# A change to a kernel

A Trainium2 kernel in raw Bass. Each change is traced through the code before it is run; then its result is given, and at the end why.

## The inputs

From the reference program:

~~~python
kernel_name = 'mk_adj_resnorm_d4_adj_256_a24c0c'
~~~

The reference program's inputs, by name, type and shape:

~~~text
x: float32 [4096, 256]
adj: int32 [4096, 4096]
L0_gnn_W: float32 [4, 256, 64]
L0_gnn_a: float32 [4, 128, 1]
L1_gnn_W: float32 [256, 256]
L1_gnn_a1: float32 [64]
L1_gnn_a2: float32 [64]
L2_gnn_W: float32 [256, 256]
L2_gnn_a_src: float32 [256, 1]
L2_gnn_a_dst: float32 [256, 1]
L2_gnn_W_bcdt: float32 [256, 384]
L2_gnn_b_bcdt: float32 [384]
L2_gnn_abp_w: float32 [128, 256]
L2_gnn_abp_b: float32 [256]
L2_gnn_cp_w: float32 [128, 1]
L2_gnn_cp_b: float32 [1]
L2_gnn_W_hz: float32 [256, 1024]
L2_gnn_b_hz: float32 [1024]
L2_gnn_out_w: float32 [512, 256]
L2_gnn_out_b: float32 [256]
L2_gnn_fe1_w: float32 [256, 512]
L2_gnn_fe1_b: float32 [512]
L2_gnn_fe_ln_g: float32 [512]
L2_gnn_fe_ln_b: float32 [512]
L2_gnn_fe2_w: float32 [512, 256]
L2_gnn_fe2_b: float32 [256]
L2_gnn_A: float32 [128]
L2_gnn_D: float32 [1]
L2_gnn_g1_w: float32 [512, 512]
L2_gnn_g1_b: float32 [512]
L2_gnn_g_ln_g: float32 [512]
L2_gnn_g_ln_b: float32 [512]
L2_gnn_g2_w: float32 [512, 256]
L2_gnn_g2_b: float32 [256]
L2_gnn_ln_g: float32 [256]
L2_gnn_ln_b: float32 [256]
L3_gnn_W: float32 [256, 256]
L3_gnn_b: float32 [256]
L3_gnn_a: float32 [256, 1]
~~~

## The kernel

This version passes the check below. Parts that the changes do not touch are left out, as marked.

~~~python
from contextlib import ExitStack
import concourse.bass as bass
from concourse import mybir
ds = bass.ds
ALU = mybir.AluOpType
ACT = mybir.ActivationFunctionType
AX = mybir.AxisListType
RMAX = bass.bass_isa.ReduceOp.max
F32 = mybir.dt.float32
BF16 = mybir.dt.bfloat16
FP8 = mybir.dt.float8e4
U8 = mybir.dt.uint8
U32 = mybir.dt.uint32
I32 = mybir.dt.int32
P = 128
N = 4096
F = 256
T = N // P
QT = 4
QUADS = T // QT
H = 4
D = F // H
C = D + 1
PARTS = 3
KW = PARTS * C
GT = 4
GI = GT * P
NG = N // GI
BITS = 8
Q = T // BITS
WORDS = GI // 4
ONE = 0x40404040
BIG = 2.0 ** 60
SLOPES = (0.01, 0.2, 0.2)
EPS = 1e-5
CHUNK = 8
FIRST_CHUNKS = T // CHUNK
POOL_CHUNKS = {0: 3, 1: 3, 2: 3, 3: 1}
UNITS = NG * BITS
PACKED_FIRST = QUADS
PACKING = (T - PACKED_FIRST) // GT
DI = 512
SD = 128
ET = 2
EI = ET * P
EG = T // ET
CREDIT = 2
NORM_LINKS = {1: 4, 2: 2, 3: 1, 4: 2}
def values_before(l):
    return sum(POOL_CHUNKS[m] + (H - 1) * NG for m in range(l))
class Chain:
    def __init__(self, sem):
        self.sem, self.start, self.local, self.base = sem, 0, 0, 0
    def enter(self, i, per):
        self.base, self.per, self.local = self.start + i * per, per, 0
    def settle(self):
        self.start += self.local
        self.base, self.local = self.start, 0
    def leave(self, trips):
        assert self.local == self.per, (self.local, self.per)
        self.start += trips * self.per
        self.base, self.local = self.start, 0
    def next(self):
        self.local += 1
        return self.base + self.local
def gnn_kernel(nc, A, out, last_layer=3):
    with ExitStack() as ctx:
        def sb(name, shape, dt=F32):
            return ctx.enter_context(nc.sbuf_tensor(name, shape, dt))
        def sem(name):
            return ctx.enter_context(nc.semaphore(name))
# ... lines 72 to 94 left out
        sums = sb("sums", [P, 2, GT, 2, C])
# ... lines 96 to 119 left out
            def __init__(self, view):
                self.view, self.at = view, 0
            def take(self, *shape):
                n = 1
                for d in shape:
                    n *= d
                piece = self.view[:, self.at:self.at + n]
                self.at += n
                assert self.at <= self.view.shape[1]
                names = "abc"[:len(shape)]
                if len(shape) == 1:
                    return piece
                return piece.rearrange(f"p ({' '.join(names)}) -> p {' '.join(names)}", **dict(zip(names, shape)))
# ... lines 133 to 161 left out
        attn_dram = nc.dram_tensor("attn_dram", [N, F], F32)[:, :]
        bank = [ctx.enter_context(nc.psum_tensor(f"bank{i}", [P, 512], F32)) for i in range(8)]
        src_dram = [nc.dram_tensor(f"src_dram{l}", [H * T, P], F32)[:, :] for l in range(3)]
# ... lines 165 to 200 left out
        s_sums = sem("sums_made")
# ... lines 202 to 213 left out
        E.out_ps, E.hs2, E.parts = sem("e_out_in_psum"), sem("e_hs2_made"), sem("e_parts_made")
        def wide_count(i, old):
            return i * (2 * ET) - (ET if old else 0)
        def T_count(i, n):
            return i * (3 * ET) - (2 - n) * ET
        E.wide_ps, E.var, E.rstd, E.norm = (sem(n) for n in ("e_wide_in_psum", "e_wide_var", "e_wide_rstd",
                                                             "e_wide_normed"))
# ... lines 221 to 227 left out
        SUMS = NG * H + 1
        @block.sync
        def _(sp):
            def load_vector(dst, src):
                sp.dma_start(dst, src.partition_broadcast(P)).then_inc(s_w, 16)
            def load_weights(l):
# ... lines 234 to 248 left out
                elif l == 2:
                    load_vector(avec[:, 0, :], A["L2_gnn_a_src"][:, 0])
                    load_vector(avec[:, 1, :], A["L2_gnn_a_dst"][:, 0])
                else:
                    load_vector(avec[:, 0, :], A["L3_gnn_a"][:, 0])
                    load_vector(bvec[:, :], A["L3_gnn_b"])
            def load_adj(t):
                for half in range(2):
                    sp.wait_ge(s_adjbf, t * 2 + (half - 1))
                    sp.dma_start(adj_in[:, half, :], A["adj"][ds(t * P, P), half * 2048:(half + 1) * 2048])\
                        .then_inc(s_adj[half], 16)
            def score_rows(l):
                sp.wait_ge(s_src, l + 1)
                sp.dma_start(src_dram[l], srcT[:, :]).then_inc(s_srcst, 16)
                sp.wait_ge(s_srcst, 16 * (l + 1))
                flat = src_dram[l].rearrange("a b -> (a b)")
                def load(slot, grp):
                    sp.dma_start(srow[:, slot, :], flat[ds(grp * GI, GI)].partition_broadcast(P))\
                        .then_inc(s_srow[slot], 16)
                def load_next(gg, slot):
                    sp.wait_ge(s_above, (gg * 2 + (l * H * NG + slot - 1)) * BITS)
                    load(slot, gg * 2 + slot)
                first = 0
                if l == 0:
                    load(0, 0)
                    load(1, 1)
                    with sp.Fori(0, PACKING // 2) as gg:
                        for slot in range(2):
                            for i in range(GT):
                                load_adj(gg * (2 * GT) + (PACKED_FIRST + slot * GT + i))
                            load_next(gg + 1, slot)
                    first = 1 + PACKING // 2
                with sp.Fori(first, H * NG // 2) as gg:
                    for slot in range(2):
                        load_next(gg, slot)
            def dense2():
                def store(begin, end):
                    sp.dma_start(attn_dram[:, begin:end].rearrange("(t p) f -> p t f", p=P),
                                 attn2[:, :, begin:end]).then_inc(E.stored, 16)
                def load(*matrices):
                    for name, m in matrices:
                        sp.dma_start(m, A[f"L2_gnn_{name}"].rearrange("(k p) f -> p k f", p=P))\
                            .then_inc(E.weights, 16)
# ... lines 292 to 307 left out
                for name, r in row.items():
                    src = A[f"L2_gnn_{name}"]
                    src = src[:, 0] if name == "cp_w" else src
                    sp.dma_start(r, src.partition_broadcast(P)).then_inc(E.rows, 16)
                def load_attention(g):
                    sp.dma_start(hatt, attn_dram[ds(g * EI, EI), :].rearrange("(t p) f -> p t f", p=P))\
                        .then_inc(E.hatt, 16)
                load_attention(0)
                with sp.Fori(1, EG) as g:
                    sp.wait_ge(E.T_ps, g * (3 * ET) - 2 * ET + ET)
                    sp.wait_ge(E.parts, g)
                    load_attention(g)
            sp.dma_start(x[:, :, :], A["x"].rearrange("(t p) f -> p t f", p=P)).then_inc(s_x, 16)
            load_weights(0)
            for half in range(2):
                sp.dma_start(adj_in[:, half, :], A["adj"][0:P, half * 2048:(half + 1) * 2048])\
                    .then_inc(s_adj[half], 16)
            with sp.Fori(1, PACKED_FIRST) as t:
                load_adj(t)
            for l in range(4):
# ... lines 328 to 341 left out
        loaded_weights = [16 * 10, 16 * 19, 16 * 22, 16 * 25]
        def value_parts(eng, chain, vtmp, kind, j0, n, p, slot):
            big, rest = vtmp[:, 0, 0:n, :], vtmp[:, 1, 0:n, :]
            e = emul[:, kind, ds(p, 1), ds(j0, n)].rearrange("p a n -> p n a")
            part = [values[:, slot, ds(j0, n), kind * KW + i * C:kind * KW + (i + 1) * C] for i in range(PARTS)]
            eng.tensor_copy(big[:, :, D:C], e)
            eng.tensor_tensor(big[:, :, 0:D], h[:, ds(j0, n), ds(p * D, D)],
# ... lines 349 to 359 left out
            eng.nop(nofuse=True)
            return eng.tensor_tensor(part[2], rest, part[1], ALU.subtract)
        VALUE_LINKS = 4
        @block.gpsimd
        def _(pool):
            chain = Chain(s_pool)
            pool.memset(exponents[:, 1:1 + GT], -1.0)
            for i, signal in enumerate((s_quot, s_quot)):
                pool.memset(credits[:, i:i + 1], 0.0).then_inc(signal, 1)
# ... lines 369 to 375 left out
            for k in range(BITS):
                last = pool.tensor_scalar(powers[:, k, :], ident[:, :], float(2 ** k), None, ALU.mult)
            last.then_inc(s_const, 1)
            chain.settle()
            def make_rstd(l, q):
                pool.wait_ge(s_var, q + ((l - 1) * QUADS + 1))
                pool.nop(nofuse=True)
                pool.tensor_scalar(lnst[:, :, 8:9], lnst[:, :, 7:8], EPS, None, ALU.add).then_inc(s_pool, 1)
                pool.wait_ge(s_pool, chain.next())
                pool.tensor_tensor(lnst[:, :, 9:10], lnst[:, :, 8:9],
                                   minus_half.unsqueeze(2).to_broadcast([P, QT, 1]), ALU.pow)\
                    .then_inc(s_rstd, 1)
            def rstd_of_quads(l):
                with pool.Fori(0, QUADS) as q:
                    chain.enter(q, 1)
                    make_rstd(l, q)
                chain.leave(QUADS)
            def stage_x():
                pool.wait_ge(s_x, 16)
                with pool.Fori(0, QUADS) as q:
                    pool.wait_ge(s_xtps, q * 2 + 1)
                    pool.nop(nofuse=True)
                    pool.tensor_copy(xs, x[:, ds(q * QT, QT), :]).then_inc(s_xmade, QT)
            def global_max(l):
                n = H if l < 3 else 1
                pool.wait_ge(s_pmax, l + 1)
                pool.partition_all_reduce(smax[:, 1, 0:n], smax[:, 0, 0:n], P, RMAX).then_inc(s_max, 1)
            def first_values(l):
                if l < 3:
                    pool.wait_ge(s_exps, l + 1)
                else:
                    pool.wait_ge(s_emul, 1)
                with pool.Fori(0, POOL_CHUNKS[l]) as c:
                    chain.enter(c, VALUE_LINKS)
                    value_parts(pool, chain, vtmp_pool, 0, c * CHUNK, CHUNK, 0, 0).then_inc(s_vals, 1)
                chain.leave(POOL_CHUNKS[l])
            def quotient(l, p, g, par):
                target = attn2 if l == 2 else h
                pool.wait_ge(s_sums, p * NG + g + (l * SUMS + 3))
                pool.nop(nofuse=True)
                dst = target[:, ds(g * GT, GT), ds(p * D, D)]
                if l < 3:
                    c = [cmul[:, s, ds(p, 1), ds(g * GT, GT)].rearrange("p a n -> p n a")
                         .to_broadcast([P, GT, C]) for s in range(2)]
                    pool.tensor_tensor(quot[:, 0], sums[:, par, :, 0, :], c[0], ALU.mult)
                    pool.tensor_tensor(quot[:, 1], sums[:, par, :, 1, :], c[1], ALU.mult)\
                        .then_inc(s_pool, 1)
                    pool.wait_ge(s_pool, chain.next())
# ... lines 424 to 431 left out
                    pool.nop(nofuse=True)
                else:
                    total, inverse = sums[:, par, :, 0, :], quot[:, 1, :, 0:1]
                    pool.tensor_scalar(quot[:, 0, :, 0:1], total[:, :, D:C],
                                       2e-38, None, ALU.max).then_inc(s_pool, 1)
                    pool.wait_ge(s_pool, chain.next())
                    pool.nop(nofuse=True)
# ... lines 439 to 442 left out
                done = pool.tensor_tensor(dst, total[:, :, 0:D],
                                          inverse.to_broadcast([P, GT, D]), ALU.mult)
                done.then_inc(s_quot, 1)
            def attention(l):
                kinds = 2 if l < 3 else 1
                per_group = VALUE_LINKS * kinds + (3 if l < 3 else 2)
                for p in range(H if l < 3 else H - 1):
                    links = per_group - (0 if p < H - 1 else VALUE_LINKS * kinds)
                    if p < H - 1:
                        pool.wait_ge(s_unit, p * UNITS + (CREDIT + l * H * UNITS))
                    with pool.Fori(0, NG // 2) as gg:
                        for par in range(2):
                            g = gg * 2 + par
                            chain.enter(g, links)
                            if p < H - 1:
                                for kind in range(kinds):
                                    made = value_parts(pool, chain, vtmp_pool, kind, g * GT, GT, p + 1, 1 - p % 2)
                                made.then_inc(s_vals, 1)
                            quotient(l, p, g, par)
                    chain.leave(NG)
                if l < 3:
                    return
                quotient(3, H - 1, 0, 0)
                quotient(3, H - 1, 1, 1)
                make_rstd(4, 0)
                chain.settle()
                with pool.Fori(1, NG // 2) as gg:
                    chain.enter(gg - 1, 2 * (2 + 1))
                    for par in range(2):
                        quotient(3, H - 1, gg * 2 + par, par)
                        make_rstd(4, gg * 2 + (par - 1))
                chain.leave(NG // 2 - 1)
                make_rstd(4, QUADS - 1)
                chain.settle()
            def rstd(stats, waits, at, signal):
                pool.wait_ge(waits, at)
                pool.nop(nofuse=True)
                pool.tensor_scalar(stats[:, 8:9], stats[:, 7:8], EPS, None, ALU.add).then_inc(s_pool, 1)
                pool.wait_ge(s_pool, chain.next())
                pool.nop(nofuse=True)
                pool.tensor_tensor(stats[:, 9:10], stats[:, 8:9], minus_half, ALU.pow).then_inc(signal, 1)
            def dense2():
                pool.wait_ge(E.stored, 32)
                pool.wait_ge(E.rows, 16 * (4 + len(row)))
                def scale_wide(at, tiles, gain, shift):
                    for t in range(ET):
                        pool.wait_ge(E.norm, at + (t + 1))
                        pool.tensor_tensor(tiles[:, t, :], tiles[:, t, :], row[gain], ALU.mult).then_inc(s_pool, 1)
                        pool.wait_ge(s_pool, chain.next())
                        pool.tensor_tensor(tiles[:, t, :], tiles[:, t, :], row[shift], ALU.add).then_inc(E.lin, 1)
                def step(i, new, old):
# ... lines 494 to 501 left out
                    if old:
                        pool.wait_ge(E.hatt, i * 16)
                        pool.wait_ge(E.henh, i)
                        pool.tensor_tensor(fused, hatt, hs2, ALU.subtract)
                        pool.tensor_tensor(base, henh, hs2, ALU.add).then_inc(E.parts, 1)
                        pool.wait_ge(E.gate, i)
                        pool.nop(nofuse=True)
# ... lines 509 to 515 left out
                        for t in range(ET):
# ... lines 517 to 525 left out
                            pool.tensor_tensor(xt, xt, fused[:, t:t + 1, :], ALU.add).then_inc(E.x, 1)
                step(0, True, False)
                chain.settle()
                with pool.Fori(1, EG) as i:
                    chain.enter(i - 1, 2 * ET + 2 * ET + 2 + 3 * ET)
                    step(i, True, True)
                chain.leave(EG - 1)
                step(EG, False, True)
                chain.settle()
            for l in range(last_layer + 1):
                if l == 3:
                    dense2()
                if l > 0:
                    rstd_of_quads(l)
                else:
                    stage_x()
                global_max(l)
# ... lines 543 to 549 left out
        def _(act):
            def dense(l, q):
                for half in range(2):
                    act.wait_ge(s_xtps, q * 2 + (l * 2 * QUADS + half + 2))
                    act.activation(xT[:, 2 * half:2 * half + 2].rearrange("p t k n -> p (t k n)"), bank[half][:, :],
                                   ACT.Copy).then_inc(s_xt, 1)
                if l > 0:
# ... lines 557 to 565 left out
            def tanh_rows(q):
                act.wait_ge(s_tanhin, q + 1)
                for i in range(QT):
                    last = act.activation(ex[:, i, :], low[:, i, :], ACT.Tanh,
                                          accum_out=scores[:, 0, ds(q * QT + i, 1)])
                last.then_inc(s_tanh, 1)
            def elu_exp(q):
                act.wait_ge(s_elumin, q + 1)
                act.activation(ex, low, ACT.Exp).then_inc(s_eluexp, 1)
            def stats(l):
                if l < 3:
                    act.wait_ge(s_srcps, l + 1)
                    act.activation(srcT[:, :], bank[4][:, 0:P], ACT.Copy).then_inc(s_src, 1)
                act.wait_ge(s_shift, l + 1)
                e, c = (m[:, :, :, :].rearrange("p k h t -> p k (h t)") for m in (emul, cmul))
                if l < 3:
                    act.activation(e[:, 1], e[:, 0], ACT.Exp, scale=SLOPES[l])
                    act.activation(e[:, 0], e[:, 0], ACT.Exp)
                    act.activation(c, c, ACT.Exp).then_inc(s_exps, 1)
                else:
                    act.activation(emul[:, 0, 0, :], emul[:, 0, 0, :], ACT.Exp).then_inc(s_exps, 1)
            def attention(l):
                with act.Fori(0, H // 2) as pp:
                    for slot in range(2):
                        p = pp * 2 + slot
                        act.activation(kpass[:, slot:slot + 1, :], kscores[:, ds(p, 1), :], ACT.Copy)\
                            .then_inc(s_kpass, 1)
                        act.wait_ge(s_kpass, p + (l * H + 1))
                        act.nop(nofuse=True)
                        with act.Fori(0, NG // 2) as gg:
                            for par in range(2):
                                act.wait_ge(s_srow[par], (p * (NG // 2) + gg + (l * H * NG // 2 + 1)) * 16)
                                act.nop(nofuse=True)
                                for k in range(BITS):
                                    act.wait_ge(s_sides, (p * NG + gg * 2) * BITS
                                                + (l * H * UNITS + par * BITS + k - 1 + CREDIT))
                                    act.nop(nofuse=True)
                                    for q in range(Q):
                                        last = act.activation(
                                            above[:, k % 2, q, :], srow[:, par, :], ACT.Relu, scale=BIG,
                                            bias=kpass[:, slot, q * BITS + k:q * BITS + k + 1], saturate=False)
                                    last.then_inc(s_above, 1)
            def dense2():
                act.wait_ge(E.ready, 1)
                def copy_T(at, scale):
                    for t in range(ET):
                        act.wait_ge(E.T_ps, at + (t + 1))
                        act.activation(wideT[:, t].rearrange("p k n -> p (k n)"), bank[(7, 5)[t]][:, :],
                                       ACT.Copy, scale=scale).then_inc(E.T, 1)
                def tanhs(at, out_tiles, tiles):
                    for t in range(ET):
                        act.wait_ge(E.lin, at + (t + 1))
                        act.activation(out_tiles[t], tiles[:, t, :], ACT.Tanh, scale=0.5).then_inc(E.tanh, 1)
                def gates(i, b):
                    act.wait_ge(E.hz_ps, i * 4 + b + 1)
                    if b >= 2:
                        act.wait_ge(E.uT, i * 4 + (b - 1))
                    act.activation(h_part[:, b % 2, :], bank[1 + b % 2][:, 0:EI], ACT.Identity,
                                   bias=c_hz[:, b:b + 1])
                    act.activation(z_part[:, b % 2, :], bank[1 + b % 2][:, EI:2 * EI], ACT.Identity,
                                   bias=c_hz[:, 4 + b:5 + b])
                    act.activation(z_tanh[:, b % 2, :], bank[1 + b % 2][:, EI:2 * EI], ACT.Tanh, scale=0.5,
                                   bias=c_hz_half[:, b:b + 1]).then_inc(E.z_tanh, 1)
                def step(i, new, old):
# ... lines 630 to 659 left out
                    if old:
                        act.wait_ge(E.gate_in, i)
                        act.activation(gate, gate, ACT.Tanh, scale=0.5).then_inc(E.gate, 1)
                step(0, True, False)
                with act.Fori(1, EG) as i:
                    step(i, True, True)
                step(EG, False, True)
            for l in range(last_layer + 1):
                if l == 3:
                    dense2()
                if l == 1:
# ... lines 671 to 674 left out
                    dense(l, QUADS - 1)
                elif l == 3:
                    dense(l, 0)
                    with act.Fori(1, QUADS) as q:
                        tanh_rows(q - 1)
                        dense(l, q)
                    tanh_rows(QUADS - 1)
                else:
                    with act.Fori(0, QUADS) as q:
                        dense(l, q)
# ... lines 685 to 693 left out
        def _(pe):
            def dense(l, q):
                for half in range(2):
                    for i in (2 * half, 2 * half + 1):
                        pe.wait_ge(s_xmade, q * QT + (l * T + i + 1))
                        for k in range(2):
                            last = pe.transpose(bank[half][:, (i % 2 * 2 + k) * P:(i % 2 * 2 + k + 1) * P],
                                                xs[:, i, k * P:(k + 1) * P], ident[:, :])
                    last.then_inc(s_xtps, 1)
                pe.wait_ge(s_h, q * QT + (l * T + 1))
                width = F + 2 * H if l < 3 else F
                for i in range(QT):
                    pe.wait_ge(s_xt, q * 2 + (l * 2 * QUADS + i // 2 + 1))
# ... lines 707 to 710 left out
            def pack(t):
                for half in range(2):
                    pe.wait_ge(s_adjbf, t * 2 + half + 1)
                    pe.wait_ge(s_packed, t * 2 + (half + 1))
                    pe.nop(nofuse=True)
                    for q in range(2):
                        for k in range(BITS):
                            j = q * BITS + k
                            last = pe.matmul(bank[6 + half][:, q * P:(q + 1) * P],
                                             adj_bf[:, half, j * P:(j + 1) * P], powers[:, k, :],
                                             start=(k == 0), stop=(k == BITS - 1))
                    last.then_inc(s_packmm, 1)
            def src_rows(l):
                pe.wait_ge(s_h, T * (l + 1) + 1)
                pe.transpose(bank[4][:, 0:P], scores[:, 0:H, :].rearrange("p h t -> p (h t)"), ident[:, :])\
                    .then_inc(s_srcps, 1)
            def group(l, slot, par, at, packing=None):
                for k in range(BITS):
                    pe.wait_ge(s_sides, at * BITS + (l * H * UNITS + k + 1 + CREDIT))
                    pe.nop(nofuse=True)
                    for q in range(Q):
                        v = values[:, slot, q * BITS + k, :]
                        first, final = (k == 0 and q == 0), (k == BITS - 1 and q == Q - 1)
                        for it in range(GT):
                            acc = bank[GT * par + it]
                            rows = slice(it * P, (it + 1) * P)
                            if l < 3:
                                pe.matmul(acc[:, 0:KW], pos[:, k % 2, q, :].bitcast(FP8)[:, rows], v[:, 0:KW],
                                          start=first, stop=final, skip_group_check=True)
                                last = pe.matmul(acc[:, KW:2 * KW], neg[:, k % 2, q, :].bitcast(FP8)[:, rows],
                                                 v[:, KW:2 * KW], start=False, stop=final, skip_group_check=True)
                            else:
                                last = pe.matmul(acc[:, 0:KW], edge[:, k % 2, q, :].bitcast(FP8)[:, rows],
                                                 v[:, 0:KW], start=first, stop=final)
                    last.then_inc(s_unit, 1)
                    if packing is not None and k % 2 == 0:
                        pack(packing + k // 2)
            def one_pass(l, slot, p):
                pe.wait_ge(s_vals, p * NG + (values_before(l) + POOL_CHUNKS[l]))
                pe.nop(nofuse=True)
                with pe.Fori(0, NG // 2) as gg:
                    for par in range(2):
                        pe.wait_ge(s_sums, p * NG + gg * 2 + (l * SUMS + par + 1))
                        pe.nop(nofuse=True)
                        group(l, slot, par, p * NG + gg * 2 + par)
            def attention(l):
                pe.wait_ge(s_vfirst, sum(FIRST_CHUNKS - POOL_CHUNKS[m] for m in range(l + 1)))
                if l > 0:
                    with pe.Fori(0, H // 2) as pp:
                        for slot in range(2):
                            one_pass(l, slot, pp * 2 + slot)
                    return
                pe.wait_ge(s_vals, POOL_CHUNKS[0])
                for begin, end in ((0, PACKING), (PACKING, NG)):
                    with pe.Fori(begin, end) as g:
                        pe.wait_ge(s_sums, g + 2)
                        pe.nop(nofuse=True)
                        group(0, 0, 0, g, g * GT + PACKED_FIRST if begin == 0 else None)
                pe.wait_ge(s_sums, NG + 2)
                for p in range(1, H):
                    one_pass(0, p % 2, p)
            def dense2():
                pe.wait_ge(E.weights, 16 * 8)
                def product(dst, lhsT, rhs):
                    for k in range(len(lhsT)):
                        last = pe.matmul(dst, lhsT[k], rhs[k], start=(k == 0), stop=(k == len(lhsT) - 1))
                    return last
                def rows(m, t):
                    return [m[:, k, t * P:(t + 1) * P] for k in range(m.shape[1])]
                def blocks(m, a=None, b=None):
                    return [m[:, k, a:b] for k in range(m.shape[1])]
                def transposes(t, sources):
                    for i, src in enumerate(sources):
                        last = pe.transpose(bank[(7, 5)[t]][:, i * P:(i + 1) * P], src, ident[:, :])
                    last.then_inc(E.T_ps, 1)
                def cut(tile, n):
                    return [tile[:, i * P:(i + 1) * P] for i in range(n)]
                def g1_product(i, t):
                    pe.wait_ge(E.T, T_count(i, 0) + (t + 1))
                    product(bank[3 + t][:, :], blocks(wideT[:, t]), blocks(m_g1)).then_inc(E.wide_ps, 1)
                def step(i, new, old):
# ... lines 792 to 851 left out
                    if new:
# ... lines 853 to 862 left out
                        last.then_inc(E.fe2_ps, 1)
                step(0, True, False)
                with pe.Fori(1, EG) as i:
                    step(i, True, True)
                step(EG, False, True)
            pe.wait_ge(s_const, 2)
            pe.wait_ge(s_x, 16)
# ... lines 870 to 885 left out
        def _(dve):
            chain = Chain(s_dve)
            def fold_weights(l):
                dve.wait_ge(s_w, loaded_weights[l])
                for k in range(2):
                    for s in range(2):
                        if l < 3:
# ... lines 893 to 896 left out
                            if l < 2:
                                dve.tensor_reduce(weights[:, k, col:col + H],
                                                  product.rearrange("p (h d) -> p h d", h=H), AX.X, ALU.add)\
                                    .then_inc(s_dve, 1)
                                dve.wait_ge(s_dve, chain.next())
                            else:
                                for hd in range(H):
                                    dve.tensor_reduce(weights[:, k, col + hd:col + hd + 1], product,
                                                      AX.X, ALU.add).then_inc(s_dve, 1)
                                    dve.wait_ge(s_dve, chain.next())
                chain.settle()
                dve.memset(credits[:, 8 + l:9 + l], 0.0).then_inc(s_wfix, 1)
            def convert(t):
                for half in range(2):
                    dve.wait_ge(s_adj[half], (t + 1) * 16)
                    dve.wait_ge(s_packmm, t * 2 + (half + 1))
                    dve.tensor_scalar(adj_bf[:, half, :], adj_in[:, half, :], 0, None, ALU.is_gt)\
                        .then_inc(s_adjbf, 1)
            def store_packed(t):
                for half in range(2):
                    dve.wait_ge(s_packmm, t * 2 + (half + 1 + CREDIT))
                    dve.tensor_copy(packed_bytes[:, 2 * half:2 * half + 2, ds(t * P, P)],
                                    bank[6 + half][:, 0:2 * P].rearrange("p (q n) -> p q n", q=2))\
                        .then_inc(s_packed, 1)
            def pack(t):
                convert(t)
                store_packed(t)
            def norm_first(l, q):
                if l == 1:
                    dve.tensor_scalar(low, h[:, ds(q * QT, QT), :], 0.0, None, ALU.min).then_inc(s_elumin, 1)
            def norm_stats(l, q):
                xq, hq = (m[:, ds(q * QT, QT), :] for m in (x, h))
                if l == 1:
# ... lines 930 to 937 left out
                    dve.nop(nofuse=True)
                elif l in (2, 4):
                    dve.tensor_tensor(xq, xq, hq, ALU.add).then_inc(s_dve, 1)
                    dve.wait_ge(s_dve, chain.next())
# ... lines 942 to 950 left out
            def normalize(l, q):
                if l <= last_layer:
                    dve.wait_ge(s_xtps, q * 2 + (l * 2 * QUADS + 1))
                    if isinstance(q, int) and q == 0:
                        if l > 1:
                            dve.wait_ge(s_xkept, (l - 1) * QUADS)
                    else:
                        dve.wait_ge(s_xkept, q + (l - 1) * QUADS)
                dve.wait_ge(s_rstd, q + ((l - 1) * QUADS + 1))
                for i in range(QT):
                    xt = x[:, ds(q * QT + i, 1), :]
                    normed = xs[:, i:i + 1, :] if l <= last_layer else xt
                    dve.tensor_scalar(normed, xt, lnst[:, i, 6:7], lnst[:, i, 9:10], ALU.subtract, ALU.mult)\
                        .then_inc(s_xmade, 1)
            def between(l):
                norm_first(l, 0)
                norm_stats(l, 0)
                if l == 3:
# ... lines 969 to 982 left out
                    chain.settle()
                    return
                chain.settle()
                with dve.Fori(1, QUADS) as q:
# ... lines 987 to 992 left out
            def tanh_in(q):
                dve.wait_ge(s_h, q * QT + (3 * T + 1 + QT))
                dve.tensor_tensor(low, h[:, ds(q * QT, QT), :], bvec[:, :].unsqueeze(1).to_broadcast([P, QT, F]),
                                  ALU.add).then_inc(s_tanhin, 1)
            def tanh_scores(q):
                dve.wait_ge(s_tanh, q + 1)
                dve.tensor_tensor(low, ex, avec[:, 0:1, :].to_broadcast([P, QT, F]), ALU.mult).then_inc(s_dve, 1)
                dve.wait_ge(s_dve, chain.next())
                dve.tensor_reduce(scores[:, H, ds(q * QT, QT)], low, AX.X, ALU.add).then_inc(s_dve, 1)
                dve.wait_ge(s_dve, chain.next())
            def rest_of_first_values(l):
                with dve.Fori(POOL_CHUNKS[l], FIRST_CHUNKS) as c:
                    chain.enter(c - POOL_CHUNKS[l], VALUE_LINKS)
                    value_parts(dve, chain, vtmp_dve, 0, c * CHUNK, CHUNK, 0, 0).then_inc(s_vfirst, 1)
                chain.leave(FIRST_CHUNKS - POOL_CHUNKS[l])
                dve.wait_ge(s_vfirst, sum(FIRST_CHUNKS - POOL_CHUNKS[m] for m in range(l + 1)))
            def stats(l):
                n = H if l < 3 else 1
                if l < 3:
                    dve.wait_ge(s_h, T * (l + 1) + 1)
                src, dst = scores[:, 0:H, :], scores[:, H:H + n, :]
                dve.tensor_reduce(smax[:, 0, 0:n], dst, AX.X, ALU.max).then_inc(s_pmax, 1)
                dve.wait_ge(s_max, l + 1)
                top = smax[:, 1, 0:n].unsqueeze(2).to_broadcast([P, n, T])
                shifted = dve.tensor_tensor(emul[:, 0, 0:n, :], dst, top, ALU.subtract)
                if l == 3:
                    shifted.then_inc(s_shift, 1)
                    dve.tensor_scalar(zrow[:, 0, 0, :], scores[:, 0, :], 0.0, None, ALU.not_equal).then_inc(s_dve, 1)
                    dve.wait_ge(s_dve, chain.next())
                    dve.wait_ge(s_exps, 4)
                    for hd in range(1, H):
                        last = dve.tensor_tensor(emul[:, 0, hd, :], emul[:, 0, 0, :], zrow[:, 0, 0, :], ALU.mult)
                    last.then_inc(s_dve, 1)
                    dve.wait_ge(s_dve, chain.next())
                    dve.tensor_copy(emul[:, 0, 0, :], emul[:, 0, 1, :]).then_inc(s_emul, 1)
                    chain.settle()
                    dve.wait_ge(s_emul, 1)
                    rest_of_first_values(l)
                    return
                z, az, m = (zrow[:, i] for i in range(3))
                dve.tensor_tensor(z, src, top, ALU.add).then_inc(s_dve, 1)
                dve.wait_ge(s_dve, chain.next())
                dve.tensor_scalar(az, z, SLOPES[l], None, ALU.mult).then_inc(s_dve, 1)
                dve.wait_ge(s_dve, chain.next())
                dve.tensor_tensor(m, z, az, ALU.max).then_inc(s_dve, 1)
                dve.wait_ge(s_dve, chain.next())
                dve.tensor_tensor(cmul[:, 0], z, m, ALU.subtract)
                dve.tensor_tensor(cmul[:, 1], az, m, ALU.subtract)
                dve.tensor_scalar(kscores[:, :, :], dst, BIG, None, ALU.mult).then_inc(s_shift, 1)
                chain.settle()
                dve.wait_ge(s_exps, l + 1)
                with dve.Fori(0, FIRST_CHUNKS) as c:
                    chain.enter(c, VALUE_LINKS + 1)
                    value_parts(dve, chain, vtmp_dve, 1, c * CHUNK, CHUNK, 0, 0).then_inc(s_dve, 1)
                    dve.wait_ge(s_dve, chain.next())
                chain.leave(FIRST_CHUNKS)
                rest_of_first_values(l)
            def evacuate(l, half, slot, count):
                kinds = 2 if l < 3 else 1
                dve.wait_ge(s_unit, count * BITS + (l * H * UNITS + CREDIT))
                dve.wait_ge(s_quot, count + (l * H * NG + CREDIT - 1))
                for it in range(GT):
                    parts = bank[GT * half + it][:, 0:kinds * KW].rearrange("p (k a c) -> p k c a", k=kinds, a=PARTS)
                    last = dve.tensor_reduce(sums[:, slot, it, 0:kinds, :], parts, AX.X, ALU.add)
                last.then_inc(s_sums, 1)
            LINKS = {0: 2 * BITS, 1: 2 * BITS, 2: 2 * BITS, 3: 0}
            def output_norm(q, k):
                xq, hq = (m[:, ds(q * QT, QT), :] for m in (x, h))
                if k == 2:
                    dve.wait_ge(s_quot, q + (4 * H * NG - NG + 1 + CREDIT))
                    dve.tensor_tensor(xq, xq, hq, ALU.add).then_inc(s_dve, 1)
                elif k == 3:
                    dve.wait_ge(s_dve, chain.next())
                    dve.nop(nofuse=True)
                    for i in range(QT):
                        last = dve.bn_stats(lnst[:, i, 0:6], x[:, ds(q * QT + i, 1), :].squeeze(1))
                    last.then_inc(s_dve, 1)
                elif k == 4:
                    dve.wait_ge(s_dve, chain.next())
                    dve.nop(nofuse=True)
                    for i in range(QT):
                        last = dve.bn_aggr(lnst[:, i, 6:8], lnst[:, i, 0:6])
                    last.then_inc(s_var, 1)
                elif k in (6, 7):
                    dve.wait_ge(s_rstd, q + (3 * QUADS + 1))
                    for i in (0, 1) if k == 6 else (2, 3):
                        xt = x[:, ds(q * QT + i, 1), :]
                        dve.tensor_scalar(xt, xt, lnst[:, i, 6:7], lnst[:, i, 9:10], ALU.subtract, ALU.mult)\
                            .then_inc(s_xmade, 1)
            def group(l, g, gg, par, banks_before, packing=None, norm=None):
                if norm is None:
                    chain.enter(g, LINKS[l])
                else:
                    chain.enter(norm, 2)
                for k in range(BITS):
                    unit = g * BITS + (l * H * UNITS + k)
                    r = k % 2
                    shift = (6 - k, ALU.logical_shift_left) if k <= 6 else (1, ALU.logical_shift_right)
                    words = packed[:, :, ds(gg * (2 * WORDS) + par * WORDS, WORDS)]
                    if l == 3:
                        dve.wait_ge(s_unit, unit - 1 + CREDIT)
                        dve.tensor_scalar(edge[:, r], words, shift[0], ONE, shift[1], ALU.bitwise_and)\
                            .then_inc(s_sides, 1)
                    else:
                        dve.tensor_scalar(edge[:, r], words, shift[0], ONE, shift[1], ALU.bitwise_and)\
                            .then_inc(s_dve, 1)
                        dve.wait_ge(s_dve, chain.next())
                        dve.wait_ge(s_above, unit + 1)
                        dve.wait_ge(s_unit, unit - 1 + CREDIT)
                        dve.tensor_tensor(pos[:, r], edge[:, r], above[:, r].bitcast(U32), ALU.bitwise_and)\
                            .then_inc(s_dve, 1)
                        dve.wait_ge(s_dve, chain.next())
                        dve.tensor_tensor(neg[:, r], edge[:, r], pos[:, r], ALU.bitwise_xor).then_inc(s_sides, 1)
                    if k == (1 if packing is None else 0) and banks_before is not None:
                        evacuate(l, banks_before, 1 - par, g)
                    if packing is not None and k % 2 == 0:
                        convert(packing + k // 2)
                    if packing is not None and k % 2 == 1:
                        store_packed(packing + k // 2)
                    if norm is not None:
                        output_norm(norm, k)
            def one_pass(l, p, first=0):
                with dve.Fori(first, NG // 2) as gg:
                    for par in range(2):
                        group(l, p * NG + gg * 2 + par, gg, par, 1 - par)
            def attention(l):
                if l == 0:
                    for begin, end in ((0, PACKING // 2), (PACKING // 2, NG // 2)):
                        with dve.Fori(begin, end) as gg:
                            for par in range(2):
                                group(0, gg * 2 + par, gg, par, 0,
                                      gg * (2 * GT) + (PACKED_FIRST + par * GT) if begin == 0 else None)
                    evacuate(0, 0, 1, NG)
                    group(0, NG, 0, 0, None)
                    group(0, NG + 1, 0, 1, 0)
                    one_pass(0, 1, 1)
                    with dve.Fori(2, H) as p:
                        one_pass(0, p)
                elif l < 3:
                    with dve.Fori(0, H) as p:
                        one_pass(l, p)
                else:
                    with dve.Fori(0, H - 1) as p:
                        one_pass(l, p)
                    last_pass = (H - 1) * NG
                    for par in range(2):
                        group(3, last_pass + par, 0, par, 1 - par)
                    with dve.Fori(1, NG // 2) as gg:
                        for par in range(2):
                            group(3, gg * 2 + (last_pass + par), gg, par, 1 - par, norm=gg * 2 + (par - 2))
                    chain.leave(NG - 2)
                    evacuate(3, 1, 1, H * NG)
                    for q in (QUADS - 2, QUADS - 1):
                        for k in range(BITS):
                            output_norm(q, k)
                    chain.settle()
                    return
                if LINKS[l]:
                    chain.leave(H * NG)
                evacuate(l, 1, 1, H * NG)
            def dense2():
                dve.wait_ge(E.rows, 16 * (4 + len(row)))
                dve.tensor_tensor(row["b_bcdt"][:, 2 * SD:], row["b_bcdt"][:, 2 * SD:], row["A"], ALU.add)\
                    .then_inc(s_dve, 1)
                dve.wait_ge(s_dve, chain.next())
                dve.tensor_scalar(ecol[:, 24:25], c_cp, 1.0, None, ALU.add).then_inc(s_dve, 1)
                dve.wait_ge(s_dve, chain.next())
                dve.tensor_scalar(c_d_twice, c_d, 2.0, None, ALU.mult)
                dve.tensor_scalar(c_hz_half, c_hz[:, 4:8], 0.5, None, ALU.mult).then_inc(E.ready, 1)
                chain.settle()
                def both(name):
                    return row[name].unsqueeze(1).to_broadcast([P, ET, row_widths[name]])
                def stats(tile, st, signal):
                    n = tile.shape[-1]
                    dve.bn_stats(st[:, 0:6], tile).then_inc(s_dve, 1)
                    dve.wait_ge(s_dve, chain.next())
                    dve.nop(nofuse=True)
                    dve.bn_aggr(st[:, 6:8], st[:, 0:6]).then_inc(signal, 1)
                def wide_in(at, which, tiles, bias):
                    for t in range(ET):
                        dve.wait_ge(E.wide_ps, at + (t + 1))
                        dve.tensor_tensor(tiles[:, t, :], bank[3 + t][:, :], row[bias], ALU.add).then_inc(s_dve, 1)
                        dve.wait_ge(s_dve, chain.next())
                        dve.nop(nofuse=True)
                        stats(tiles[:, t, :], est[:, which, t, :], E.var)
                def wide_norm(at, which, tiles):
                    for t in range(ET):
                        dve.wait_ge(E.rstd, at + (t + 1))
                        dve.tensor_scalar(tiles[:, t, :], tiles[:, t, :], est[:, which, t, 6:7],
                                          est[:, which, t, 9:10], ALU.subtract, ALU.mult).then_inc(E.norm, 1)
                def wide_silu(at, tanh_tiles, tiles):
                    for t in range(ET):
                        dve.wait_ge(E.tanh, at + (t + 1))
                        dve.scalar_tensor_tensor(out=tiles[:, t, :], in0=tanh_tiles[t], scalar=1.0,
                                                 in1=tiles[:, t, :], op0=ALU.add, op1=ALU.mult).then_inc(E.silu, 1)
                def gated(i, b):
                    dve.wait_ge(E.z_tanh, i * 4 + b + 1)
                    dve.scalar_tensor_tensor(out=z_part[:, b % 2, :], in0=z_tanh[:, b % 2, :], scalar=1.0,
                                             in1=z_part[:, b % 2, :], op0=ALU.add, op1=ALU.mult)\
                        .then_inc(s_dve, 1)
                    dve.wait_ge(s_dve, chain.next())
                    dve.scalar_tensor_tensor(out=uT[:, b, :], in0=z_part[:, b % 2, :], scalar=c_d_twice,
                                             in1=h_part[:, b % 2, :], op0=ALU.add, op1=ALU.mult)\
                        .then_inc(E.uT, 1)
                def step(i, new, old):
                    if new:
                        for t in range(ET):
# ... lines 1200 to 1202 left out
                            dve.wait_ge(s_dve, chain.next())
                            dve.tensor_reduce(ecol[:, 16 + t:17 + t], bcdt[:, t, 2 * SD:3 * SD], AX.X, ALU.max,
                                              negate=True).then_inc(E.top, 1)
                        for t in range(ET):
# ... lines 1207 to 1223 left out
                    if new:
                        for t in range(ET):
                            dve.tensor_tensor(c_prod, bcdt[:, t, SD:2 * SD], row["cp_w"], ALU.mult)\
                                .then_inc(s_dve, 1)
                            dve.wait_ge(s_dve, chain.next())
                            dve.tensor_reduce(ecol[:, 26 + t:27 + t], c_prod, AX.X, ALU.add).then_inc(s_dve, 1)
                            dve.wait_ge(s_dve, chain.next())
                            dve.tensor_tensor(ecol[:, 22 + t:23 + t], ecol[:, 26 + t:27 + t],
# ... lines 1232 to 1247 left out
                    if new:
                        dve.wait_ge(E.out_ps, i + 1)
                        if old:
                            dve.wait_ge(E.parts, i)
                        dve.scalar_tensor_tensor(out=hs2, in0=bank[0][:, :].rearrange("p (t f) -> p t f", t=ET),
                                                 scalar=0.5, in1=both("out_b"), op0=ALU.mult, op1=ALU.add)\
                            .then_inc(s_dve, 1)
                        dve.wait_ge(s_dve, chain.next())
                        for t in range(ET):
                            last = dve.tensor_scalar(hs2[:, t, :], hs2[:, t, :], ecol[:, 22 + t:23 + t], None,
                                                     ALU.mult)
                        last.then_inc(E.hs2, 1)
# ... lines 1260 to 1262 left out
                    if old:
# ... lines 1264 to 1267 left out
                        for t in range(ET):
                            dve.wait_ge(E.frstd, (i - 1) * ET + (t + 1))
                            dve.tensor_scalar(fused[:, t, :], fused[:, t, :], est[:, 2, t, 6:7],
                                              est[:, 2, t, 9:10], ALU.subtract, ALU.mult).then_inc(E.fnorm, 1)
                step(0, True, False)
                chain.settle()
                with dve.Fori(1, EG) as i:
                    chain.enter(i - 1, 10 * ET + 5)
                    step(i, True, True)
                chain.leave(EG - 1)
                step(EG, False, True)
                chain.settle()
                dve.wait_ge(E.x, T)
            for i, signal in enumerate((s_sides, s_sides, s_h, s_packed, s_packed)):
                dve.memset(credits[:, 3 + i:4 + i], 0.0).then_inc(signal, 1)
            for it in range(GT):
                dve.memset(bank[it][:, :], 0.0)
                last = dve.memset(bank[GT + it][:, :], 0.0)
            last.then_inc(s_const, 1)
            dve.memset(credits[:, 2:3], 0.0).then_inc(s_sums, 1)
            for l in range(last_layer + 1):
                if l == 3:
                    dense2()
                fold_weights(l)
                if l == 0:
                    with dve.Fori(0, QUADS) as t:
                        pack(t)
                else:
                    dve.wait_ge(s_quot, l * H * NG + CREDIT)
                    between(l)
# ... lines 1298 to 1304 left out
def kernel(**inputs):
# ... lines 1306 to 1308 left out
    from concourse.bass_utils import run_bass_kernel_spmd as _run
    nc = _bacc.Bacc("TRN2", target_bir_lowering=False, num_devices=1)
    arrays, args = {}, {}
    for name, a in inputs.items():
        a = _np.ascontiguousarray(a)
        arrays[f"in_{name}_dram"] = a
        args[name] = nc.dram_tensor(f"in_{name}_dram", a.shape, _mybir.dt.from_np(a.dtype),
                                    kind="ExternalInput").ap()
    out = nc.dram_tensor("out_0_dram", (N, F), F32, kind="ExternalOutput").ap()
    gnn_kernel(nc, args, out)
    r = _run(nc, [arrays], core_ids=[0])
    return r.results[0]["out_0_dram"]
~~~

## The check

Each version is built for the chip and then run in the instruction-level simulator with its race detector on. The run must end, and the outputs must be finite and agree with the reference within bounds. A version can fail by a data race, a semaphore race, a deadlock, NaN or inf, wrong values, a read of memory that it has not written, or a refusal by the build. The simulator fills memory that was never written with NaN and refuses most reads of bytes that still belong to an earlier tile.

## Change 1, to the kernel above

~~~diff
--- before.py
+++ after.py
@@ -1047,13 +1047,17 @@
                     dve.wait_ge(s_dve, chain.next())
                 chain.leave(FIRST_CHUNKS)
                 rest_of_first_values(l)
-            def evacuate(l, half, slot, count):
+            def sum_parts(l, half, slot, it):
                 kinds = 2 if l < 3 else 1
+                parts = bank[GT * half + it][:, 0:kinds * KW].rearrange("p (k a c) -> p k c a", k=kinds, a=PARTS)
+                return dve.tensor_reduce(sums[:, slot, it, 0:kinds, :], parts, AX.X, ALU.add)
+            def banks_ready(l, count):
                 dve.wait_ge(s_unit, count * BITS + (l * H * UNITS + CREDIT))
                 dve.wait_ge(s_quot, count + (l * H * NG + CREDIT - 1))
+            def evacuate(l, half, slot, count):
+                banks_ready(l, count)
                 for it in range(GT):
-                    parts = bank[GT * half + it][:, 0:kinds * KW].rearrange("p (k a c) -> p k c a", k=kinds, a=PARTS)
-                    last = dve.tensor_reduce(sums[:, slot, it, 0:kinds, :], parts, AX.X, ALU.add)
+                    last = sum_parts(l, half, slot, it)
                 last.then_inc(s_sums, 1)
             LINKS = {0: 2 * BITS, 1: 2 * BITS, 2: 2 * BITS, 3: 0}
             def output_norm(q, k):
@@ -1079,7 +1083,7 @@
                         xt = x[:, ds(q * QT + i, 1), :]
                         dve.tensor_scalar(xt, xt, lnst[:, i, 6:7], lnst[:, i, 9:10], ALU.subtract, ALU.mult)\
                             .then_inc(s_xmade, 1)
-            def group(l, g, gg, par, banks_before, packing=None, norm=None):
+            def group(l, g, gg, par, banks_before, packing=None, norm=None, at_once=False):
                 if norm is None:
                     chain.enter(g, LINKS[l])
                 else:
@@ -1103,8 +1107,15 @@
                             .then_inc(s_dve, 1)
                         dve.wait_ge(s_dve, chain.next())
                         dve.tensor_tensor(neg[:, r], edge[:, r], pos[:, r], ALU.bitwise_xor).then_inc(s_sides, 1)
-                    if k == (1 if packing is None else 0) and banks_before is not None:
-                        evacuate(l, banks_before, 1 - par, g)
+                    if at_once:
+                        if k == (1 if packing is None else 0) and banks_before is not None:
+                            evacuate(l, banks_before, 1 - par, g)
+                    elif 1 <= k <= GT and banks_before is not None:
+                        if k == 1:
+                            banks_ready(l, g)
+                        summed = sum_parts(l, banks_before, 1 - par, k - 1)
+                        if k == GT:
+                            summed.then_inc(s_sums, 1)
                     if packing is not None and k % 2 == 0:
                         convert(packing + k // 2)
                     if packing is not None and k % 2 == 1:
@@ -1121,7 +1132,7 @@
                         with dve.Fori(begin, end) as gg:
                             for par in range(2):
                                 group(0, gg * 2 + par, gg, par, 0,
-                                      gg * (2 * GT) + (PACKED_FIRST + par * GT) if begin == 0 else None)
+                                      gg * (2 * GT) + (PACKED_FIRST + par * GT) if begin == 0 else None, at_once=True)
                     evacuate(0, 0, 1, NG)
                     group(0, NG, 0, 0, None)
                     group(0, NG + 1, 0, 1, 0)
~~~

### Trace

1. Hunks in order.
   - Hunk 1 splits `evacuate` into `sum_parts` (one `tensor_reduce` from one of banks 0-7 into `sums[:, slot, it]`) and `banks_ready` (waits on `s_unit`, `s_quot`). `evacuate` is rebuilt from the two and still increments `s_sums`.
   - Hunk 2 adds `at_once=False` to `group`.
   - Hunk 3 keeps the old call under `at_once`. Otherwise one bank is summed at each of k = 1, 2, 3, 4, with the waits at k = 1 and the `s_sums` increment at k = 4.
   - Hunk 4 passes `at_once=True` in the first pass of layer 0.

2. Is the rebuilt `evacuate` the old one? `banks_ready(l, count)` holds the same two waits, then four reduces for it = 0..3, then `last.then_inc(s_sums, 1)`. The access pattern is copied: KW = 3*65 = 195, so 390 columns for l < 3 and 195 for l = 3, both inside 512. `kinds` is now computed in `sum_parts`, and `dve`, `sums`, `bank` are closure names. The operands (one PSUM input, SBUF output on VectorE) are unchanged, so legality is settled.

3. How many `s_sums` increments arise per layer? The spread path sums it = k-1 = 0, 1, 2, 3, since GT = 4 and BITS = 8, and increments once. For layers 1-3 the counts are 0..31 in groups plus 32 at the end: 33 = SUMS. Layer 0 has counts 0..7 at once, 8 by `evacuate(0, 0, 1, NG)`, none in group 8 (`None`), 9..31 spread, and 32 last: again 33. The base is 1 from the credit memset, so every threshold keeps its meaning.

4. Can PE overwrite banks that DVE has not yet summed? In group g DVE sums half 1-par, the result of group g-1. The next writer of that half is PE group g+1, behind `pe.wait_ge(s_sums, p * NG + gg * 2 + (l * SUMS + par + 1))`. For local group G that is G+1 in the layer, so counts 0..G-1 are done. Take G = 10: it needs count 9, whose increment sits on the k = 4 reduce of DVE group 9. The three earlier reduces precede it on VectorE, which the Trainium skill describes as a strict FIFO queue. While they run, PE can only write half par, which is different banks; by the Trainium skill's collision rule, different banks do not collide. The `s_sums` wait and its `nop` close this.

5. Are reads at k = 2..4 still behind the end of PE's previous group? `s_unit` carries base 2 by its thresholds. `banks_ready(l, g)` waits for g*8 + l*256 + 2, so all units of group g-1 are complete. The wait stands before the k = 1 reduce, and later reduces follow on the same engine. PE cannot reopen the half in between, by step 4.

6. Does the delayed write of `sums` meet a GPSIMD read? Count c writes slot (c-1)%2. The slot's previous reader is the quotient of group c-3. The wait `count + (l * H * NG + CREDIT - 1)` with two initial `s_quot` credits means c-1 quotients of this layer are done, groups 0..c-2. That covers c-3. The new reader, the quotient of group c-1, waits `p * NG + g + (l * SUMS + 3)` = c+2 in the layer, that is 1 + counts 0..c. It needs count c, whose increment is now on the fourth reduce. A partly filled slot is therefore never read.

7. Does the later increment make a cycle? At k = 4 of group c DVE waits `s_unit >= unit - 1 + CREDIT`, so PE units 0, 1, 2 of group c must be complete. Count c thus newly depends on PE group c having started.
   - Middle trip: PE group c needs count c-1, which is earlier.
   - Pass boundary, c = 8 in layer 1: PE also waits `s_vals` for all eight groups of the next pass's values. GPSIMD makes the values of g = 7 before `quotient(l, p, 7, 1)`, after quotient 6. Quotient 6 needs count 7, from DVE group 7. Only quotient 7 needs count 8, so the values exist first.
   - c = 16: the values made at g = 7 of pass 1 follow quotient 14, which needs count 15. The same order holds.
   - GPSIMD's `s_unit` wait at the start of pass p needs PE passes before p complete, which needs nothing later.

8. What about layer 0's first pass, where only half 0 is used? There PE waits `s_sums, g + 2`, so count g must be done before unit 0 of group g. A spread sum ending at k = 4 would need unit 2 of group g first, which would be a cycle. Both loops in that pass receive `at_once=True`: with packing k = 0, without it k = 1. At k = 1 DVE waits only for units up to g*8-1. Group 8 has no sum, as count 8 came from the explicit `evacuate`; group 9 spreads count 9 over half 0 while PE fills half 1, its wait being 10 = counts 0..8. Group 10 returns to half 0 and waits 11, which count 9 meets. The exemption covers exactly the trips that need it.

9. Does layer 3's interleaved norm close a cycle? In last-pass group g', q = g'-2. At k = 6 `output_norm` waits `s_rstd` for q. GPSIMD runs quotients 0, 1, rstd 0, quotient 2, rstd 1, and so on, so rstd q stands behind quotient q+1 = g'-1. That quotient needs count 24+g', incremented at k = 4 of this very group. The sum stands before `output_norm(norm, k)` and k = 4 is before k = 6; `s_var` for q also comes at k = 4. First trip g' = 2: rstd 0 stands behind quotient 1, which needs count 26, made at k = 4. Last trip g' = 7: rstd 5 stands behind quotient 6, count 31 at k = 4. The margin has shrunk from five units to two but remains.

10. Does an earlier wait, at k = 1 to 4, need that count? k = 2 waits quotient q, which needs count 24+g'-1, made one group before. GPSIMD reaches quotient q after rstd q-2, of DVE group g'-2. The k = 3 and k = 4 waits are on `s_dve`, incremented by the k = 2 and k = 3 norm instructions; the inserted reduces do not touch `s_dve`, so the chain of 2 per trip stays intact.

11. At group 0 of layers 1-3, banks 4-7 hold older contents and count 0 sums them into slot 1, as before. Could another engine use banks 4-7 during k = 1..4? `src_rows` writes bank 4 before attention, ACT reads it before `s_exps`, and DVE waits `s_exps`. PE group 1 waits for count 0. The reads only move later, behind the same waits. Parts of `attention`, `dense` and `dense2` callers are left out; the printed orders suffice here.

12. Does `s_sums` gain a competing increment? The printed increments all come from DVE in program order, one per count. `above`, `edge`, `pos` and `neg` handling is untouched, and the reduces share none of those bytes.

13. No fault was found. The riskiest new access is the reduce of the fourth bank at k = 4, after PE has advanced in the same group. It is closed by PE's `s_sums` wait before it returns to that half, and the only region without a second half keeps `at_once=True`. The forecast is that the version passes.

Verdict before the run: it passes the check (chance of passing: 94 in 100).

### Result

The version passed the check. It also gave the right result on a Trainium2 chip.

## Why change 1 passed

A near version deadlocked:

~~~text
DeadlockException: Deadlock detected!
simulate(): machine quiescent with 9 timeline(s) still parked — deadlock:
  Core 0: PE waits for DVE, DVE waits for PE.
  The program has branches, so an instruction said to be still to come may never run.
  Core 0: PE is stuck at I-6823 (EventSemaphore, just before kernel.py:738): sums_made (Sem138) is 8 and must be >= 9. DVE I-13193 (TensorReduce, kernel.py:1053) adds 1 on each pass of its loop, and DVE is stuck in that loop at I-13257; 21 more instructions would add to it.
[cut]
~~~

From that version to this one:

~~~diff
--- before.py
+++ after.py
@@ -1084,5 +1084,5 @@
                         dve.tensor_scalar(xt, xt, lnst[:, i, 6:7], lnst[:, i, 9:10], ALU.subtract, ALU.mult)\
                             .then_inc(s_xmade, 1)
-            def group(l, g, gg, par, banks_before, packing=None, norm=None):
+            def group(l, g, gg, par, banks_before, packing=None, norm=None, at_once=False):
                 if norm is None:
                     chain.enter(g, LINKS[l])
@@ -1108,8 +1108,8 @@
                         dve.wait_ge(s_dve, chain.next())
                         dve.tensor_tensor(neg[:, r], edge[:, r], pos[:, r], ALU.bitwise_xor).then_inc(s_sides, 1)
-                    if packing is not None or banks_before != 1 - par:
+                    if at_once:
                         if k == (1 if packing is None else 0) and banks_before is not None:
                             evacuate(l, banks_before, 1 - par, g)
-                    elif 1 <= k <= GT:
+                    elif 1 <= k <= GT and banks_before is not None:
                         if k == 1:
                             banks_ready(l, g)
@@ -1133,5 +1133,5 @@
                             for par in range(2):
                                 group(0, gg * 2 + par, gg, par, 0,
-                                      gg * (2 * GT) + (PACKED_FIRST + par * GT) if begin == 0 else None)
+                                      gg * (2 * GT) + (PACKED_FIRST + par * GT) if begin == 0 else None, at_once=True)
                     evacuate(0, 0, 1, NG)
                     group(0, NG, 0, 0, None)
~~~

The weakest place is the first pass of layer 0. All eight groups there use banks 0-3, because packing uses banks 6 and 7. PE waits `pe.wait_ge(s_sums, g + 2)`, which needs counts 0 to g before unit 0 of group g. A sum spread over k = 1 to 4 would deadlock there; `at_once=True` on that call keeps all four reduces at k = 0 or k = 1.

The near version chose by `packing is not None or banks_before != 1 - par`. PACKING is 6, so groups 6 and 7 have no packing. Group 6 (par 0) has banks_before 0 != 1 and stays at once. Group 7 (par 1) has 0 == 0, so it spreads.

PE at group 7 needs 7 + 2 = 9, while 1 plus counts 0 to 6 is 8: "sums_made (Sem138) is 8 and must be >= 9". The missing increment sits at k = 4. At k = 2 DVE already waits `s_unit` for 58 - 1 + 2 = 59, which needs unit 0 of group 7, and PE has not started that group. The DVE wait is likely that one, as the message names no semaphore for it. The rule, a cycle of two waits, comes from the code; the message gives PE's semaphore and says that DVE waits for PE.

Elsewhere the halves alternate, and PE's wait in `one_pass` asks only for counts up to G-1.

The trace in hindsight. The forecast was right. Step 8 decided it: it found the cycle that a spread sum would make in layer 0's first pass and the flag that removes it. The near version's run shows that cycle at group 7. 

Step 11 leans on left-out parts of `dense`, of `dense2` and of the code that calls `attention` for the users of banks 4-7. Step 5 infers the credit of `s_unit` from thresholds; the credits in steps 3 and 6 are printed as memsets. The pass settles these for the simulator, and the correct result on a chip supports them there. It also settles the doubt in steps 9 and 10 about the norm interleaved in layer 3.

To carry over. When work that ends in a semaphore increment is spread over later loop steps, find each place where the consumer needs that increment before it starts the same group. Test the selecting condition on each call there, including trips where a parity happens to match.
